# A change to a kernel

A Trainium2 kernel in raw Bass. Each change is traced through the code before it is run; then its result is given, and at the end why.

## The inputs

From the reference program:

~~~python
kernel_name = 'mk_adaln_attn_ffn_d1_seqx_r8_0cfcb1'
~~~

The reference program's inputs, by name, type and shape:

~~~text
x: float32 [8, 128, 128]
cond_1024: float32 [8, 128]
L0_cond_Wx: float32 [128, 128]
L0_cond_Wh: float32 [128, 128]
L0_cond_b: float32 [128]
L0_attn_latent_w: float32 [128, 36]
L0_attn_latent_b: float32 [36]
L0_attn_Wd_w: float32 [16, 128, 36]
L0_attn_Wd_b: float32 [16, 36]
L0_attn_out_w: float32 [576, 128]
L0_attn_out_b: float32 [128]
L0_cond2_conv_b: float32 [128]
L0_cond2_Wp: float32 [128, 128]
L0_cond2_bp: float32 [128]
L0_cond2_Ws: float32 [128, 64]
L0_cond2_bs: float32 [64]
L0_cond2_A_log: float32 [64]
L0_cond2_dt_log: float32 [64]
L0_cond2_Wo: float32 [64, 128]
L0_cond2_bo: float32 [128]
L0_ffn_Wqkv: float32 [6, 128, 3072]
L0_ffn_q_scale: float32 [6, 64]
L0_ffn_k_scale: float32 [6, 64]
L0_ffn_Wo: float32 [6, 1024, 128]
L0_ffn_ln_g: float32 [6, 128]
L0_ffn_ln_b: float32 [6, 128]
L0_ffn_W1: float32 [6, 128, 682]
L0_ffn_b1: float32 [6, 682]
L0_ffn_W2: float32 [6, 341, 128]
L0_ffn_b2: float32 [6, 128]
~~~

## The kernel

This version passes the check below. Parts that the changes do not touch are left out, as marked.

~~~python
from contextlib import ExitStack
import concourse.bass as bass
import numpy as np
from concourse import mybir
ALU = mybir.AluOpType
ACT = mybir.ActivationFunctionType
AX_X = mybir.AxisListType.X
F32 = mybir.dt.float32
BF16 = mybir.dt.bfloat16
F32R = mybir.dt.float32r
I32 = mybir.dt.int32
P = 128
NB = 8
T = 128
D = 128
MASKED = -1e30
AH, AL = 16, 36
ODD = 64
SN = 64
DEPTH, FH, FD, WIN = 6, 16, 64, 32
INNER = FH * FD
FI = 341
# ... lines 23 to 29 stand in the diff
TANH_N = (-2.76076847742355e-16, 2.00018790482477e-13, -8.60467152213735e-11, 5.12229709037114e-08,
          1.48572235717979e-05, 6.37261928875436e-04, 4.89352455891786e-03)
TANH_Q = (1.19825839466702e-06, 1.18534705686654e-04, 2.26843463243900e-03, 4.89352518554385e-03)
# ... lines 33 to 35 left out
REST_BANKS_H, REST_BANKS_X = (2, 3), (4, 6)
# ... lines 37 to 42 left out
def constants():
    half = np.arange(0, FD, 2, dtype=np.float32)
    inv_freq = (1.0 / 10000.0 ** (half / FD)).astype(np.float32)
    t = np.arange(T, dtype=np.float32)
    freqs = t[:, None] * inv_freq[None, :]
    base = ((half + 0.4 * FD) / (1.4 * FD)).astype(np.float32)
    power = (t - T // 2) / np.float32(WIN // 2)
# ... lines 50 to 56 stand in the diff
    window = np.where((i < j) | (i > j + WIN), MASKED, 0.0)
    shift = (j == i + 1).astype(np.float32)
    return {
# ... lines 60 to 69 left out
def heads_of(tile, n, d=FD):
    return tile.rearrange("p (h d) -> p h d", d=d)
def program(nc, A, out):
    ctx = ExitStack()
    with ctx:
        def sb(name, shape, dt=F32):
            return ctx.enter_context(nc.sbuf_tensor(name, shape, dt))
        def sem(name):
            return ctx.enter_context(nc.semaphore(name))
        bank = ctx.enter_context(nc.psum_tensor("bank", [P, 8, BANK], F32))
# ... lines 80 to 109 left out
        w1 = sb("w1", [D, 2, 2 * FI])
        b1 = sb("b1", [P, 2, 2 * FI])
# ... lines 112 to 115 left out
        qk_scale = sb("qk_scale", [P, 2, DEPTH, FD])
        rope_l = sb("rope_l", [P, DEPTH, 4, FD])
# ... lines 118 to 120 left out
        X = sb("X", [P, NB, D])
# ... lines 122 to 124 left out
        prob = sb("prob", [P, FH * T])
        probT = sb("probT", [P, FH, T])
        att = sb("att", [P, INNER])
        attT = sb("attT", [P, 8, T])
        qT = sb("qT", [P, 8, T])
# ... lines 130 to 136 stand in the diff
        x1T = sb("x1T", [D, 2, NB - 1 + T])
        gate_z = sb("gate_z", [SN, NB * T + 2])
        gate_zb = gate_z[:, 0:NB * T].rearrange("p (b t) -> p b t", t=T)
# ... lines 140 to 150 left out
        ss = sb("ss", [P, 4, 8])
        rs = sb("rs", [P, 4, 8])
        halfs = sb("halfs", [P, 8])
        eps = sb("eps", [P, 1])
        warm = sb("warm", [P, 2])
        qk = sb("qk", [P, 4, BANK])
        xm = sb("xm", [P, 2, D])
# ... lines 158 to 162 left out
        xnT = sb("xnT", [D, T])
# ... lines 164 to 171 left out
        def own(which, *shape):
            size, at = int(np.prod(shape)), own_at[which]
# ... lines 174 to 215 left out
        ring = nc.dram_tensor('diag_ring', (RING, P, 2, NB, D), F32, kind='Internal').ap()
# ... lines 217 to 290 left out
        warm_ready = sem("warm_ready")
        xs_ready = sem("xs_ready")
        xT_ready = sem("xT_ready")
        xsT_ready = sem("xsT_ready")
        qkv_ready = sem("qkv_ready")
        sq_ready = sem("sq_ready")
# ... lines 297 to 318 stand in the diff
        sh_ready = sem("sh_ready")
        st_link = sem("st_link")
        var_ready = sem("var_ready")
# ... lines 322 to 324 left out
        xnT_copied = sem("xnT_copied")
        hg_ready = sem("hg_ready")
# ... lines 327 to 333 left out
        x_ready = sem("x_ready")
# ... lines 335 to 348 left out
        def value(eng, x):
            return x if isinstance(x, int) else eng.snap(x)
        def place(eng, unit):
            return value(eng, unit % NB), value(eng, unit // NB), value(eng, (unit // NB) % 2)
        def one(tile, n):
            return tile[:, n] if isinstance(n, int) else tile[:, bass.ds(n, 1)].rearrange(
                "p a n -> p (a n)")
# ... lines 356 to 360 left out
        def _(sp):
# ... lines 362 to 371 left out
            for n, name in enumerate(("L0_ffn_q_scale", "L0_ffn_k_scale")):
                sp.dma_start(qk_scale[:, n].rearrange("p l d -> p (l d)"),
                             over_rows(A[name].rearrange("l d -> (l d)"), DEPTH * FD)).then_inc(in_const, 16)
# ... lines 375 to 410 left out
            def send_diagonals_x(step, slot):
                for d in range(2):
                    src = x_part[d][:, step, :] if isinstance(step, int) else x_part[d][:, bass.ds(step, 1), :].rearrange(
                        "p a n -> p (a n)")
                    dst = bass.AP(ring.tensor, (slot * P * 2 + d) * NB * D, [[2 * NB * D + 1, P], [D, NB], [1, 1]])
# ... lines 416 to 454 left out
            for layer in range(2, DEPTH):
                sp.wait_ge(in_w, LAYER_LOADS * layer)
                sp.wait_ge(x_ready, NB * layer)
# ... lines 458 to 462 left out
        def _(pool):
# ... lines 464 to 487 left out
            pool.memset(kv_aug[:], 1.0).then_inc(pool_up, 1)
            pool.wait_ge(in_const, IN_CONST)
# ... lines 490 to 496 stand in the diff
            pool.memset(xsT[:], 0.0)
            pool.memset(decay[:], 1.0).then_inc(pool_up, 1)
            pool.wait_ge(pool_up, 2)
            pool.memset(decay[:, :, 0:1], 0.0)
            for layer in range(DEPTH):
                for n in range(2):
                    pool.tensor_tensor(rope_l[:, layer, 2 * n:2 * n + 2, :], rope[:, 2 * n:2 * n + 2, :],
                                       qk_scale[:, n, layer, :].unsqueeze(1).to_broadcast([P, 2, FD]), ALU.mult)
            pool.wait_ge(cond_ready, 1)
            for k in range(NB):
                pool.tensor_scalar(conv_w[:, k, :], wp[:], condT[:, k:k + 1], None, ALU.mult)
            def triangle(n, src, half, done):
                rows = slice(4 * half, 4 * half + 4)
                pool.tensor_tensor(tri[n][:, rows, :], upto[:].unsqueeze(1).to_broadcast([P, 4, D]),
                                   src[:, rows].unsqueeze(2).to_broadcast([P, 4, D]), ALU.mult).then_inc(done, 1)
            def place_sums_x(half, count):
# ... lines 513 to 515 left out
                pool.tensor_tensor(adds[1][:, rows, :, 1], src,
                                   offset[:, 0:1].unsqueeze(2).to_broadcast([P, 4, D]), ALU.add)
                pool.tensor_scalar(adds[1][:, rows, 0:D - 1, 2], src[:, :, 0:D - 1], -1.0, OFFSET, ALU.mult, ALU.add).then_inc(
                    sum_placed[1], 1)
            def diagonal(n, d, half, values, done):
                rows = slice(4 * half, 4 * half + 4)
                pool.tensor_tensor(diag[n][:, d, rows, :], eye[:].unsqueeze(1).to_broadcast([P, 4, D]),
                                   values.unsqueeze(2).to_broadcast([P, 4, D]), ALU.mult).then_inc(done, 1)
            def minus_h(count):
                pool.wait_ge(guess_placed, count)
                pool.tensor_tensor(adds[0][:, 0:4, 0:D - 1, 2], adds[0][:, 0:4, 0:D - 1, 1],
                                   signs[:, 1:2].unsqueeze(2).to_broadcast([P, 4, D - 1]), ALU.mult).then_inc(minus_placed[0], 1)
# ... lines 528 to 530 left out
            pool.tensor_scalar(minus_eye, eye[:], -1.0, None, ALU.mult).then_inc(rnn_const, 1)
# ... lines 532 to 538 left out
            with pool.Fori(0, T) as t:
                this, two = value(pool, t + 1), value(pool, 2 * t)
# ... lines 541 to 560 left out
            pool.tensor_tensor(x_tok[:], x_tok[:], outb[:].unsqueeze(1).to_broadcast([P, NB, D]),
                               ALU.add).then_inc(pool_up, 1)
            def keep(i, par, new, mid, old, ahead):
                if mid:
                    pool.wait_ge(a_x1, value(pool, i))
                    pool.tensor_copy(one(X1, value(pool, i - 1)), x1s[:, 1 - par, :]).then_inc(a_kept, 1)
            slots(pool, NB, 3, keep)
            def slot(i, par, new, score, mid, old, ahead):
                def link(ins, semaphore, count):
# ... lines 570 to 589 stand in the diff
                def norm():
                    half = place(pool, i - 2)[2]
                    pool.wait_ge(var_ready, i - 1)
                    link(pool.tensor_tensor(rstd[:, 0:1], mv[:, 1:2], eps[:], ALU.add), ln_link, i - 1)
# ... lines 594 to 603 stand in the diff
        @block.scalar
        def _(act):
            act.wait_ge(xT_pe, 2)
            act.copy(xT[:, 0:T, 4:8].rearrange("c t b -> c b t"), heads_of(bank[:, 1, :], 4, T)).then_inc(xT_sb, 1)
            act.wait_ge(bp_pe, 1)
            act.activation(bpc[:], bank[:, 3, 0:1], ACT.Identity, bias=bp[:], scale=1.0).then_inc(bpc_ready, 1)
            def lower_h():
                for n in range(4, 8):
                    ins = act.activation(diag[0][:, 1, n, :], eye[:], ACT.Copy, scale=part[:, 1, n:n + 1])
                ins.then_inc(diag_lower_h[1], 1)
            def triangle_mid():
                for n in (2, 3):
                    ins = act.activation(tri[0][:, n, :], upto[:], ACT.Copy, scale=h_now[:, n:n + 1])
                ins.then_inc(tri_h_mid, 1)
            def take_sums_x(half, count):
                sums_ = bank[:, SUM_BANKS_X[half], :]
                act.wait_ge(sum_ready[1], count)
                act.activation(guess_x[:, 4 * half:4 * half + 4, 1:], sums_.rearrange("p (n k) -> p n k", k=D),
                               ACT.Identity, bias=offset[:, 1:2], scale=1.0).then_inc(guessed, 1)
                act.activation(bank[:, REST_BANKS_X[half], :], sums_, ACT.Identity, bias=offset[:, 0:1],
                               scale=-1.0).then_inc(less_guess, 1)
            def place_guess_h(half, count):
                act.wait_ge(sum_ready[0], count)
                act.activation(adds[0][:, 4 * half:4 * half + 4, :, 1], bank[:, half, :].rearrange("p (n k) -> p n k", k=D),
                               ACT.Identity, bias=offset[:, 0:1], scale=1.0).then_inc(guess_placed, 1)
            def less_guess_of_h():
                act.activation(bank[:, REST_BANKS_H[1], :], bank[:, 1, :], ACT.Identity, bias=offset[:, 1:2],
                               scale=-1.0).then_inc(less_guess_h, 1)
            def place_minus_h():
                act.activation(adds[0][:, 4:8, 0:D - 1, 2],
                               bank[:, 1, :].rearrange("p (n k) -> p n k", k=D)[:, :, 0:D - 1], ACT.Identity,
                               bias=offset[:, 1:2], scale=-1.0).then_inc(minus_placed[1], 1)
# ... lines 636 to 654 left out
            with act.Fori(0, T) as t:
                this, two = value(act, t + 1), value(act, 2 * t)
# ... lines 657 to 675 left out
            def latent(i, par, new, mid, old, ahead):
                i = value(act, i)
                four = value(act, 4 * i)
                two = value(act, 2 * i)
                def exp(n, sub):
                    act.wait_ge(a_sub, sub)
                    act.activation(prob[:, 1024 * n:1024 * n + 1024], prob[:, 1024 * n:1024 * n + 1024], ACT.Exp,
                                   scale=float(D // AH) ** -0.5).then_inc(a_exp, 1)
                def probs(c):
                    act.wait_ge(a_pT, four + (c - 3))
                    act.copy(probT[:, 4 * c:4 * c + 4, :], heads_of(bank[:, 4 + c % 2, :], 4, T)).then_inc(a_pTe, 1)
                if new:
                    act.wait_ge(a_kv, i + 1)
                    act.activation(kvT[:, par, :], bank[0:ODD + AL, 7, 0:T], ACT.Identity, bias=latb[:],
                                   scale=1.0).then_inc(a_kvT, 1)
                if mid:
                    exp(1, two)
                if new:
                    act.wait_ge(a_kn, i + 1)
                    act.copy(kv_aug[:, par, 0:AL], bank[:, 7, T:T + AL]).then_inc(a_kna, 1)
# ... lines 696 to 698 left out
                if old:
                    act.wait_ge(a_x1T, i - 1)
                    act.copy(x1T[:, par, NB - 1:], bank[:, 1, 0:T]).then_inc(a_x1Te, 1)
# ... lines 702 to 706 left out
                if old:
# ... lines 708 to 711 left out
                    act.activation(one(gate_c, b), bank[SN:2 * SN, 0, 0:T], ACT.Tanh, bias=bpc[SN:2 * SN, :],
                                   scale=1.0).then_inc(g_pre, 1)
                if mid:
                    act.wait_ge(a_zT, two - 1)
                    act.copy(attT[:, 0:3, :], heads_of(bank[:, 4, 0:3 * T], 3, T)).then_inc(a_zTe, 1)
                    act.wait_ge(a_zT, two)
                    act.copy(attT[:, 3, :], bank[:, 5, 0:T])
                    act.copy(attT[0:64, 4, :], bank[0:64, 5, T:2 * T]).then_inc(a_zTe, 1)
# ... lines 720 to 725 left out
            act.activation(gate_e[:], gate_e[:], ACT.Exp, scale=-1.0).then_inc(g_a, 1)
            act.wait_ge(g_a, 2)
            act.activation(gate_e[:], gate_e[:], ACT.Ln, bias=1.0).then_inc(g_a, 1)
            def bring(unit, par):
                act.wait_ge(x_ready, unit + 1)
                act.copy(xs[:, par, :], one(X, place(act, unit)[0])).then_inc(xs_ready, 1)
            def shifted(unit, par):
                act.wait_ge(xT_ready, unit + 1)
                act.copy(xsT[0:64, par, :], bank[0:64, 4, 0:T])
                act.copy(xsT[64:128, par, 1:T], bank[64:128, 4, 0:T - 1]).then_inc(xsT_ready, 1)
            def slot(i, par, new, score, mid, old, ahead):
                i = value(act, i)
                four = value(act, 4 * i)
                two = value(act, 2 * i)
                def square(c):
                    act.wait_ge(qkv_ready, value(act, 6 * i) + (c + 1))
                    if c >= 2 or score:
                        act.wait_ge(ss_ready, four + (c - 1))
                    act.activation(sq[:, c % 2, :], bank[:, c % 2, :], ACT.Square).then_inc(sq_ready, 1)
# ... lines 745 to 769 stand in the diff
                    layer = place(act, i - 3)[1]
# ... lines 771 to 815 stand in the diff
            act.wait_ge(warm_ready, 1)
            slots(act, UNITS, 4, slot)
        @block.vector
        def _(dve):
# ... lines 820 to 822 left out
            dve.tensor_copy(xT[:, 0:T, 0:4].rearrange("c t b -> c b t"), heads_of(bank[:, 0, :], 4, T)).then_inc(xT_sb, 1)
# ... lines 824 to 833 left out
            for link in (2, 3):
                dve.memset(fix_keep[:, :, :, link:10:3], 1.0)
# ... lines 836 to 848 left out
            def open_step(this):
                dve.wait_ge(h_made, this)
                dve.tensor_copy(h_now[:], h_own).then_inc(h_static, 1)
                dve.tensor_tensor(tri[0][:, 0:2, :], upto[:].unsqueeze(1).to_broadcast([P, 2, D]),
                                  h_own[:, 0:2].unsqueeze(2).to_broadcast([P, 2, D]), ALU.mult).then_inc(tri_h_first, 1)
                n_u = upper(part[:, 0, :], h_own)
                after(n_u)
                dve.tensor_tensor(part[:, 1, :], h_own, part[:, 0, :], ALU.subtract).then_inc(split_h, 1)
            def difference_h(half, count):
                sums_ = bank[:, half, :].rearrange("p (n k) -> p n k", k=D)
                dst = bank[:, REST_BANKS_H[half], :].rearrange("p (n k) -> p n k", k=D)
# ... lines 860 to 862 left out
                dve.scalar_tensor_tensor(out=dst[:, :, 1:], in0=sums_[:, :, 0:D - 1], scalar=-OFFSET, in1=placed[:, :, 1:],
                                         op0=ALU.add, op1=ALU.subtract).then_inc(diff_ready, 1)
# ... lines 865 to 872 left out
            def tanh():
# ... lines 874 to 898 left out
                num, den = f_guess[:, :, 1, 3], f_guess[:, :, 2, 3]
# ... lines 900 to 952 left out
            with dve.Fori(0, T // UNROLL) as turn:
                count[0] = 0
                dve.sem_clear(rnn_op)
                for u in range(UNROLL):
                    t = UNROLL * turn + u
                    this, two = value(dve, t + 1), value(dve, 2 * t)
# ... lines 959 to 978 left out
            def maxima(n, ready, done_max, done_sub, count):
                scores = bank[:, 2:4, :].rearrange("p a (h t) -> p (a h) t", t=T)
                dve.wait_ge(ready, count + 1)
                dve.tensor_reduce(mx[:, n, :], scores, AX_X, ALU.max).then_inc(done_max, 1)
                dve.wait_ge(done_max, count + 1)
                dve.tensor_tensor(prob[:, 1024 * n:1024 * n + 1024].rearrange("p (h t) -> p h t", t=T), scores,
                                  mx[:, n, :].unsqueeze(2).to_broadcast([P, 8, T]), ALU.subtract).then_inc(done_sub, 1)
            def latent(i, par, new, mid, old, ahead):
                i = value(dve, i)
                if new:
                    for c in (0, 1):
                        dve.wait_ge(a_q, 2 * i + (c + 1))
                        dve.tensor_tensor(qT[0:ODD + AL, 4 * c:4 * c + 4, :], heads_of(bank[0:ODD + AL, c, :], 4, T),
                                          wdb[:, 4 * c:4 * c + 4].unsqueeze(2).to_broadcast([ODD + AL, 4, T]),
                                          ALU.add).then_inc(a_qT, 1)
                    maxima(0, a_s, a_mx, a_sub, 2 * i)
                if mid:
                    for c in (0, 1):
                        y = bank[:, 6 + c, 0:8 * (AL + 1)].rearrange("p (h d) -> p h d", d=AL + 1)
                        rd = rden[:, 8 * c:8 * c + 8]
                        dve.wait_ge(a_pv, 2 * i + (c - 1))
                        dve.reciprocal(rd, y[:, :, AL]).then_inc(a_rd, 1)
                        dve.wait_ge(a_rd, 2 * i + (c - 1))
                        dve.tensor_tensor(att[:, 8 * c * AL:8 * (c + 1) * AL].rearrange("p (h d) -> p h d", d=AL),
                                          y[:, :, 0:AL], rd.unsqueeze(2).to_broadcast([P, 8, AL]),
                                          ALU.mult).then_inc(a_norm, 1)
                if new:
                    maxima(1, a_s, a_mx, a_sub, 2 * i + 1)
                if mid:
# ... lines 1008 to 1011 left out
                    dve.tensor_tensor(x1s[:, 1 - par, :], bank[:, 6, 0:D], one(x_tok, j), ALU.add).then_inc(a_x1, 1)
# ... lines 1013 to 1016 left out
            def link(ins):
                last[0] += 1
                ins.then_inc(g_v, 1)
                dve.wait_ge(g_v, last[0])
            dve.wait_ge(g_a, 1)
            link(dve.tensor_scalar(gate_z[:], gate_z[:], 0.0, None, ALU.max))
            dve.wait_ge(g_a, 3)
            link(dve.tensor_tensor(gate_z[:], gate_z[:], gate_e[:], ALU.add))
            rate, dt = gate_z[:, NB * T:NB * T + 1], gate_z[:, NB * T + 1:NB * T + 2]
            link(dve.tensor_scalar(small[:, 0:1], rate, dt, None, ALU.mult))
            link(dve.tensor_scalar(small[:, 1:2], small[:, 0:1], -1.0, 1.0, ALU.mult, ALU.add))
            dve.tensor_scalar(decay[:], decay[:], small[:, 1:2], None, ALU.mult)
            flat_u = gate_u[:].rearrange("p b t -> p (b t)")
            link(dve.scalar_tensor_tensor(out=gate_e[:, 0:NB * T], in0=gate_z[:, 0:NB * T], scalar=dt, in1=flat_u,
                                          op0=ALU.mult, op1=ALU.mult))
            link(dve.tensor_tensor_scan(flat_u, decay[:].rearrange("p b t -> p (b t)"), gate_e[:, 0:NB * T], 0.0,
                                        ALU.mult, ALU.add))
            link(dve.tensor_tensor(gate_c[:], gate_c[:], gate_u[:], ALU.mult))
            dve.tensor_copy(small[:, 2:3], small[:, 1:2]).then_inc(g_y, 1)
            for c in (0, 1):
                dve.wait_ge(g_out, c + 1)
                dve.tensor_tensor(X[:, 4 * c:4 * c + 4, :], heads_of(bank[:, c, :], 4, D),
                                  bo2[:].unsqueeze(1).to_broadcast([P, 4, D]), ALU.add).then_inc(x_ready, NB // 2)
            def slot(i, par, new, score, mid, old, ahead):
                i = value(dve, i)
# ... lines 1042 to 1100 stand in the diff
                    both = value(dve, i - 1)
# ... lines 1102 to 1111 stand in the diff
                    dve.tensor_scalar(xn[:, 64:128], bank[:, 6, 0:64], mv[:, 0:1], rstd[:, 1:2], ALU.subtract,
                                      ALU.mult).then_inc(xn_ready, 1)
            slots(dve, UNITS, 4, slot)
            dve.wait_ge(a_kept, NB)
            dve.wait_ge(x_ready, NB + UNITS)
            dve.tensor_tensor(o_fin[:], X[:], X1[:], ALU.add).then_inc(fin_ready, 1)
        @block.tensor
        def _(pe):
# ... lines 1120 to 1127 left out
            def times(dst, n, w, d, a, b):
                return pe.matmul(dst, w_part[:, n, w], diag[n][:, d, a:b, :].rearrange("p n k -> p (n k)"),
# ... lines 1130 to 1142 left out
            def rests_x(half, count, landed):
                a, b = 4 * half, 4 * half + 4
                at = bank[:, REST_BANKS_X[half], :]
# ... lines 1146 to 1167 left out
            with pe.Fori(0, T) as t:
                this, two = value(pe, t + 1), value(pe, 2 * t)
# ... lines 1170 to 1198 left out
            def transposed(dst, src, cols, n, done):
                for m in range(n):
                    ins = pe.transpose(dst[:, m * T:(m + 1) * T], src[:, cols + m * P:cols + (m + 1) * P], eye[:])
                ins.then_inc(done, 1)
            def prob_block(h):
                return 1024 * (h // 8) + 512 * (h % 2) + P * (h % 8 // 2)
            def probs_transposed(c, done):
                for m in range(4):
                    at = prob_block(4 * c + m)
                    ins = pe.transpose(bank[:, 4 + c % 2, m * T:(m + 1) * T], prob[:, at:at + P], eye[:])
                ins.then_inc(done, 1)
# ... lines 1210 to 1212 left out
            def scores(n, q, k, width, done):
# ... lines 1214 to 1219 left out
            def latent(i, par, new, mid, old, ahead):
                later = not isinstance(i, int) or i >= 3
                i = value(pe, i)
                four = value(pe, 4 * i)
                two = value(pe, 2 * i)
                def probs(c):
                    pe.wait_ge(a_exp, two + (c // 2 - 1))
                    if c >= 2:
                        pe.wait_ge(a_pTe, four + (c - 5))
                    elif old:
                        pe.wait_ge(a_zTe, two + (c - 3))
                    probs_transposed(c, a_pT)
                def all_scores(n):
                    if n == 1 or mid:
                        pe.wait_ge(a_sub, two + n)
                    mask(0)
                    pe.wait_ge(a_qT, two + (n + 1))
                    scores(n, qT, lambda rows, m: kvT[rows, par, :], AL, a_s)
# ... lines 1238 to 1288 left out
                if mid:
                    pe.wait_ge(a_norm, two)
                    transposed(bank[:, 4, :], att, 0, 3, a_zT)
                    pe.transpose(bank[:, 5, 0:T], att[:, 384:512], eye[:])
                    pe.transpose(bank[0:64, 5, T:2 * T], att[:, 512:576], eye[:]).then_inc(a_zT, 1)
                if mid:
                    pe.wait_ge(a_zTe, two)
# ... lines 1296 to 1315 left out
            def turn(unit, par):
                pe.wait_ge(xs_ready, unit + 1)
                pe.transpose(bank[:, 4, 0:T], xs[:, par, :], eye[:]).then_inc(xT_ready, 1)
            def slot(i, par, new, score, mid, old, ahead):
                first = isinstance(i, int) and i <= 3
                i = value(pe, i)
                four = value(pe, 4 * i)
                two = value(pe, 2 * i)
                if new:
                    _, layer, half = place(pe, i)
                    pe.wait_ge(in_w, LAYER_LOADS * layer + LAYER_LOADS)
                    w = one(qkv_w, half)
                    pe.wait_ge(xsT_ready, i + 1)
                def project(c):
                    at = (0, INNER, BANK, INNER + BANK, 2 * INNER, 2 * INNER + BANK)[c]
                    if c >= 2:
                        pe.wait_ge(rot_ready, four + (c - 1))
                    elif score:
                        pe.wait_ge(v_ready, two + (c - 1))
# ... lines 1335 to 1396 stand in the diff
                        ins = pe.matmul(bank[:, 6, 0:D], attT[:, m, :], wo_j[:, :, m, :].rearrange("p a n -> p (a n)"),
                                        start=(m == 0), stop=(m == 7))
                    ins.then_inc(o_ready, 1)
# ... lines 1400 to 1411 left out
                if old:
                    half_k = place(pe, i - 3)[2]
                    w1_k, w2_k = one(w1, half_k), w2[:, bass.ds(half_k, 1)]
# ... lines 1415 to 1473 stand in the diff
_INS = ["x", "cond_1024", "L0_cond_Wx", "L0_cond_Wh", "L0_cond_b", "L0_attn_latent_w", "L0_attn_latent_b",
        "L0_attn_Wd_w", "L0_attn_Wd_b", "L0_attn_out_w", "L0_attn_out_b", "L0_cond2_conv_b", "L0_cond2_Wp",
        "L0_cond2_bp", "L0_cond2_Ws", "L0_cond2_bs", "L0_cond2_A_log", "L0_cond2_dt_log", "L0_cond2_Wo",
# ... lines 1477 to 1492 left out
~~~

## The check

Each version is built for the chip and then run in the instruction-level simulator with its race detector on. The run must end, and the outputs must be finite and agree with the reference within bounds. A version can fail by a data race, a semaphore race, a deadlock, NaN or inf, wrong values, a read of memory that it has not written, or a refusal by the build. The simulator fills memory that was never written with NaN and refuses most reads of bytes that still belong to an earlier tile.

## Change 1, to the kernel above

~~~diff
--- before.py
+++ after.py
@@ -23,7 +23,7 @@
 FI_CUTS = [(0, 128), (128, 256), (256, FI)]
 HALF = FD // 2
 UNITS = DEPTH * NB
-PV_CUTS = [(0, 6), (6, 11), (11, 16)]
+SCORE_SCALE = 8.0
 BANK = 512
 TANH_CLAMP = 7.99881172180175781
 SMALL_SQ = float(np.float32(0.0004) * np.float32(0.0004))
@@ -50,7 +50,7 @@
     scale = (base[None, :] ** power[:, None]).astype(np.float32)
     cos, sin = np.cos(freqs), np.sin(freqs)
     rot = [np.concatenate(a, 1) for a in (
-        (cos * scale, cos * scale), (sin * scale, -sin * scale),
+        (SCORE_SCALE * cos * scale, SCORE_SCALE * cos * scale), (SCORE_SCALE * sin * scale, -SCORE_SCALE * sin * scale),
         (cos / scale, cos / scale), (sin / scale, -sin / scale))]
     i, j = np.arange(T)[:, None], np.arange(T)[None, :]
     causal = np.where(i >= j, 0.0, MASKED)
@@ -130,7 +130,9 @@
         kT = sb("kT", [P, 8, T])
         mx = sb("mx", [P, 2, 8])
         rden = sb("rden", [P, FH])
-        v_aug = sb("v_aug", [P, 2, FH, FD + 1])
+        less_mx = sb("less_mx", [P, 2, 8])
+        den = sb("den", [P, 2, 8])
+        v_tok = sb("v_tok", [P, 2, FH, FD])
         kvT = sb("kvT", [ODD + AL, 2, T])
         kv_aug = sb("kv_aug", [P, 2, AL + 1])
         x1s = sb("x1s", [P, 2, D])
@@ -297,22 +299,24 @@
         rot_ready = sem("rot_ready")
         ss_ready = sem("ss_ready")
         rot_sum = sem("rot_sum")
+        rs_ready = sem("rs_ready")
         ln_link = sem("ln_link")
         qk_ready = sem("qk_ready")
         v_ready = sem("v_ready")
-        qkT_ready = sem("qkT_ready")
-        qkT_copied = sem("qkT_copied")
+        qkT_ready = [sem("qT_ready"), sem("kT_ready")]
+        qkT_copied = [sem("qT_copied"), sem("kT_copied")]
         s_ready = sem("s_ready")
         s_max = sem("s_max")
+        s_less = sem("s_less")
         s_sub = sem("s_sub")
-        s_exp = sem("s_exp")
-        pT_ready = sem("pT_ready")
-        pT_copied = sem("pT_copied")
-        pv_ready = sem("pv_ready")
-        pv_den = sem("pv_den")
-        att_ready = sem("att_ready")
-        attT_ready = sem("attT_ready")
-        attT_copied = sem("attT_copied")
+        s_exp = [sem("s_exp%d" % n) for n in range(2)]
+        s_den = sem("s_den")
+        s_rden = [sem("s_rden%d" % n) for n in range(2)]
+        p_ready = sem("p_ready")
+        pT_ready = [sem("pT_ready%d" % n) for n in range(2)]
+        pT_copied = [sem("pT_copied%d" % n) for n in range(2)]
+        attT_ready = [sem("attT_ready%d" % n) for n in range(2)]
+        attT_copied = [sem("attT_copied%d" % n) for n in range(2)]
         o_ready = sem("o_ready")
         xm_ready = sem("xm_ready")
         xmb_ready = sem("xmb_ready")
@@ -490,7 +494,6 @@
             pool.tensor_copy(masks[:], masks32[:])
             pool.wait_ge(in_x, 64)
             pool.tensor_copy(eye16[:], eye[:])
-            pool.memset(v_aug[:], 1.0)
             pool.memset(halfs[:], -0.5)
             pool.memset(eps[:], 1e-5)
             pool.memset(x1T[:], 0.0)
@@ -570,20 +573,22 @@
                     ins.then_inc(semaphore, 1)
                     pool.wait_ge(semaphore, count)
                 i = value(pool, i)
-                def chunk(c):
+                def rotated(c):
                     pool.wait_ge(rot_ready, four + (c + 1))
                     if score:
-                        pool.wait_ge(qkT_ready, four + (c - 3))
+                        pool.wait_ge(qkT_ready[c % 2], value(pool, 2 * i + (c // 2 - 1)))
                     o, c_, s_ = (r.rearrange("p (h s d) -> p h s d", s=2, d=HALF)
                                  for r in (qk[:, c, :], rot_c[:, c % 2, :], rot_s[:, c % 2, :]))
                     pool.tensor_tensor(o, c_, s_[:, :, ::-1, :], ALU.add).then_inc(rot_sum, 1)
+                def unit_length(c):
+                    eight = value(pool, 8 * i)
                     heads_summed = value(pool, four + (c + 1))
                     pool.wait_ge(pool_up, 1)
                     pool.wait_ge(ss_ready, heads_summed)
-                    link(pool.tensor_scalar(rs[:, c, :], ss[:, c, :], 1e-24, None, ALU.max),
-                         rot_sum, twelve + (3 * c + 2))
+                    link(pool.tensor_scalar(rs[:, c, :], ss[:, c, :], 1e-24, None, ALU.max), rs_ready, eight + (2 * c + 1))
                     link(pool.tensor_tensor(rs[:, c, :], rs[:, c, :], halfs[:, 0:8], ALU.pow),
-                         rot_sum, twelve + (3 * c + 3))
+                         rs_ready, eight + (2 * c + 2))
+                    pool.wait_ge(rot_sum, four + (c + 1))
                     pool.tensor_tensor(heads_of(qk[:, c, :], 8), heads_of(qk[:, c, :], 8),
                                        rs[:, c, :].unsqueeze(2).to_broadcast([P, 8, FD]),
                                        ALU.mult).then_inc(qk_ready, 1)
@@ -594,10 +599,10 @@
                     pool.tensor_tensor(rstd[:, 1:2], rstd[:, 0:1], halfs[:, 0:1], ALU.pow).then_inc(rstd_ready, 1)
                     pool.tensor_tensor(xmb[:, par, :], xm[:, par, :], one(b2, half), ALU.add).then_inc(xmb_ready, 1)
                 if new:
-                    twelve = value(pool, 12 * i)
                     four = value(pool, 4 * i)
                     for c in range(4):
-                        chunk(c)
+                        rotated(c)
+                        unit_length(c)
                 if mid:
                     norm()
             slots(pool, UNITS, 4, slot)
@@ -745,25 +750,38 @@
                 def values(c):
                     act.wait_ge(qkv_ready, value(act, 6 * i) + (c + 5))
                     if mid:
-                        act.wait_ge(pv_ready, 3 * i - 3)
-                    act.copy(v_aug[:, par, 8 * c:8 * c + 8, 0:FD], heads_of(bank[:, c, :], 8)).then_inc(v_ready, 1)
-                def exp(n, sub):
-                    act.wait_ge(s_sub, sub)
-                    act.activation(prob[:, 1024 * n:1024 * n + 1024], prob[:, 1024 * n:1024 * n + 1024], ACT.Exp,
-                                   scale=8.0).then_inc(s_exp, 1)
+                        act.wait_ge(attT_ready[c], i - 1)
+                    act.copy(v_tok[:, par, 8 * c:8 * c + 8, :], heads_of(bank[:, c, :], 8)).then_inc(v_ready, 1)
                 def probs(c):
-                    act.wait_ge(pT_ready, four + (c - 7))
-                    act.copy(probT[:, 4 * c:4 * c + 4, :], heads_of(bank[:, 4 + c % 2, :], 4, T)).then_inc(pT_copied, 1)
+                    act.wait_ge(pT_ready[c % 2], two + (c // 2 - 3))
+                    act.copy(probT[:, 4 * c:4 * c + 4, :], heads_of(bank[:, 4 + c % 2, :], 4, T)).then_inc(
+                        pT_copied[c % 2], 1)
                 def turned(c):
-                    act.wait_ge(qkT_ready, four + (c - 3))
+                    act.wait_ge(qkT_ready[c % 2], two + (c // 2 - 1))
                     dst = (qT, kT)[c % 2]
                     h = 4 * (c // 2)
-                    act.copy(dst[:, h:h + 4, :], heads_of(bank[:, 4 + c % 2, :], 4, T)).then_inc(qkT_copied, 1)
+                    act.copy(dst[:, h:h + 4, :], heads_of(bank[:, 4 + c % 2, :], 4, T)).then_inc(qkT_copied[c % 2], 1)
+                def exp_of_rows():
+                    act.wait_ge(s_sub, i)
+                    act.activation(prob[:, 0:1024], prob[:, 0:1024], ACT.Exp).then_inc(s_exp[0], 1)
+                def exp_of_heads():
+                    act.wait_ge(s_less, i)
+                    for h in range(8):
+                        at = (h % 4) * T
+                        ins = act.activation(prob[:, 1024 + h * T:1024 + (h + 1) * T], bank[:, 2 + h // 4, at:at + T],
+                                             ACT.Exp, bias=less_mx[:, 1, h:h + 1], scale=1.0,
+                                             accum_out=den[:, 1, h:h + 1])
+                    ins.then_inc(s_exp[1], 1)
+                def attended(c):
+                    act.wait_ge(attT_ready[c], i - 1)
+                    act.copy(attT[:, 4 * c:4 * c + 4, :], heads_of(bank[:, 4 + c, :], 4, T)).then_inc(attT_copied[c], 1)
                 if new:
                     square(0)
                 if score:
+                    turned(1)
                     turned(0)
-                    turned(1)
+                if ahead:
+                    bring(i + 1, 1 - par)
                 if new:
                     square(1)
                 if old:
@@ -771,45 +789,44 @@
                     act.wait_ge(xnT_ready, i - 2)
                     act.activation(xnT[:], bank[:, 6, 0:T], ACT.Identity, scale=ln_g[:, bass.ds(layer, 1)],
                                    bias=ln_b[:, bass.ds(layer, 1)]).then_inc(xnT_copied, 1)
+                act.wait_ge(warm_ready, two + 1)
+                act.activation(warm[:, 1:2], warm[:, 0:1], ACT.Gelu).then_inc(warm_ready, 1)
                 if mid:
                     probs(0)
                     probs(1)
-                    exp(1, two - 2)
-                if score:
-                    turned(2)
-                    turned(3)
                 if new:
                     square(2)
-                if mid:
-                    probs(2)
-                    probs(3)
-                if score:
-                    exp(0, two - 1)
-                if new:
-                    square(3)
-                act.wait_ge(warm_ready, two + 1)
-                act.activation(warm[:, 1:2], warm[:, 0:1], ACT.Gelu).then_inc(warm_ready, 1)
-                if new:
-                    values(0)
                 if old:
                     act.wait_ge(gate_ready, i - 2)
                     act.activation(gate_g[:], gate_in[:], ACT.Gelu).then_inc(gelu_ready, 1)
+                if score:
+                    turned(3)
+                    turned(2)
+                act.wait_ge(warm_ready, two + 2)
+                act.activation(warm[:, 1:2], warm[:, 0:1], ACT.Exp).then_inc(warm_ready, 1)
+                if mid:
+                    probs(3)
+                if new:
+                    square(3)
+                if mid:
+                    probs(2)
+                if score:
+                    exp_of_rows()
+                if mid:
+                    attended(1)
+                    attended(0)
+                if new:
+                    values(0)
                 if ahead:
-                    bring(i + 1, 1 - par)
-                if mid:
-                    for c in (0, 1):
-                        act.wait_ge(attT_ready, two + (c - 3))
-                        act.copy(attT[:, 4 * c:4 * c + 4, :], heads_of(bank[:, 4 + c, :], 4, T)).then_inc(attT_copied, 1)
+                    shifted(i + 1, 1 - par)
                 if old:
                     act.wait_ge(hgT_ready, i - 2)
                     act.copy(hgT[:, 0:2, :], heads_of(bank[:, 7, 0:2 * T], 2, T))
                     act.copy(hgT[0:FI - 256, 2, :], bank[0:FI - 256, 7, 2 * T:3 * T]).then_inc(hgT_copied, 1)
-                if ahead:
-                    shifted(i + 1, 1 - par)
+                if score:
+                    exp_of_heads()
                 if new:
                     values(1)
-                act.wait_ge(warm_ready, two + 2)
-                act.activation(warm[:, 1:2], warm[:, 0:1], ACT.Exp).then_inc(warm_ready, 1)
             bring(0, 0)
             shifted(0, 0)
             act.copy(warm[:], eye[:, 0:2]).then_inc(warm_ready, 1)
@@ -1042,59 +1059,80 @@
                 four = value(dve, 4 * i)
                 if new:
                     layer = place(dve, i)[1]
-                    twelve = value(dve, 12 * i)
                 def rotate(c):
                     head = heads_of(bank[:, c % 2, :], 8)
                     dve.wait_ge(sq_ready, four + (c + 1))
                     if c >= 2 or score:
-                        dve.wait_ge(rot_sum, twelve + (3 * c - 5))
+                        dve.wait_ge(rot_sum, four + (c - 1))
                     for n, dst in ((0, rot_c), (1, rot_s)):
                         table = rope_l[:, bass.ds(layer, 1), 2 * (c % 2) + n, :]
                         ins = dve.tensor_tensor(heads_of(dst[:, c % 2, :], 8), head, table.to_broadcast([P, 8, FD]),
                                                 ALU.mult)
                     ins.then_inc(rot_ready, 1)
                     dve.tensor_reduce(ss[:, c, :], heads_of(sq[:, c % 2, :], 8), AX_X, ALU.add).then_inc(ss_ready, 1)
-                def normalise(c):
-                    a, b = PV_CUTS[c]
-                    o = bank[:, 6 + c % 2, 0:(b - a) * (FD + 1)].rearrange("p (h d) -> p h d", d=FD + 1)
-                    rd = rden[:, a:b]
-                    three = 3 * i + (c - 5)
-                    dve.wait_ge(pv_ready, three)
-                    dve.reciprocal(rd, o[:, :, FD]).then_inc(pv_den, 1)
-                    dve.wait_ge(pv_den, three)
-                    dve.tensor_tensor(heads_of(att[:, a * FD:b * FD], b - a), o[:, :, 0:FD],
-                                      rd.unsqueeze(2).to_broadcast([P, b - a, FD]), ALU.mult).then_inc(att_ready, 1)
-                if mid:
-                    maxima(1, s_ready, s_max, s_sub, 2 * i - 3)
+                scores = bank[:, 2:4, :].rearrange("p a (h t) -> p (a h) t", t=T)
+                def rows_of(n):
+                    return prob[:, 1024 * n:1024 * n + 1024].rearrange("p (h t) -> p h t", t=T)
+                def maximum(n, done):
+                    dve.wait_ge(s_ready, two + (n - 1))
+                    dve.tensor_reduce(less_mx[:, n, :], scores, AX_X, ALU.max, negate=True).then_inc(done, 1)
+                def subtract():
+                    dve.wait_ge(s_max, i)
+                    dve.tensor_tensor(rows_of(0), scores, less_mx[:, 0, :].unsqueeze(2).to_broadcast([P, 8, T]),
+                                      ALU.add).then_inc(s_sub, 1)
+                def denominators():
+                    dve.wait_ge(s_exp[0], i)
+                    dve.tensor_reduce(den[:, 0, :], rows_of(0), AX_X, ALU.add).then_inc(s_den, 1)
+                def reciprocals(n):
+                    if n == 0:
+                        dve.wait_ge(s_den, i)
+                    else:
+                        dve.wait_ge(s_exp[1], i)
+                    dve.reciprocal(rden[:, 8 * n:8 * n + 8], den[:, n, :]).then_inc(s_rden[n], 1)
+                def normalise(n):
+                    dve.wait_ge(s_rden[n], i)
+                    dve.tensor_tensor(rows_of(n), rows_of(n),
+                                      rden[:, 8 * n:8 * n + 8].unsqueeze(2).to_broadcast([P, 8, T]),
+                                      ALU.mult).then_inc(p_ready, 1)
+                two = value(dve, 2 * i)
+                if old:
+                    batch_k, _, half_k = place(dve, i - 3)
+                    bias = one(b1, half_k)
+                if mid:
+                    mine = xm[:, par, :]
                 if new:
                     rotate(0)
                     rotate(1)
-                if score:
-                    maxima(0, s_ready, s_max, s_sub, 2 * i - 2)
-                if new:
-                    rotate(2)
-                if mid:
-                    normalise(0)
-                    normalise(1)
-                    normalise(2)
-                if new:
-                    rotate(3)
-                if old:
-                    batch_k, _, half_k = place(dve, i - 3)
-                    bias = one(b1, half_k)
+                if old:
                     count = value(dve, 2 * i - 5)
                     dve.wait_ge(hg_ready, count)
                     dve.tensor_tensor(gate_in[:], bank[:, 7, 0:FI], bias[:, FI:2 * FI], ALU.add).then_inc(gate_ready, 1)
+                if score:
+                    maximum(0, s_max)
+                    subtract()
+                if old:
                     dve.wait_ge(hg_ready, count + 1)
                     dve.tensor_tensor(bank[:, 6, 0:FI], bank[:, 6, 0:FI], bias[:, 0:FI], ALU.add).then_inc(val_ready, 1)
+                if new:
+                    rotate(2)
+                if score:
+                    maximum(1, s_less)
                 if old:
                     dve.wait_ge(val_ready, i - 2)
                     dve.wait_ge(gelu_ready, i - 2)
                     dve.tensor_tensor(hg[:], bank[:, 6, 0:FI], gate_g[:], ALU.mult).then_inc(mul_ready, 1)
-                if mid:
-                    mine = xm[:, par, :]
+                if score:
+                    denominators()
+                if new:
+                    rotate(3)
+                if score:
+                    reciprocals(0)
+                if mid:
                     dve.wait_ge(o_ready, i - 1)
                     dve.tensor_tensor(mine, bank[:, 6, 0:D], one(X, place(dve, i - 2)[0]), ALU.add).then_inc(xm_ready, 1)
+                if score:
+                    normalise(0)
+                if mid:
                     dve.wait_ge(sh_ready, i - 1)
                     dve.bn_stats(stats[:, 0, :], mine[:, 0:64])
                     dve.bn_stats(stats[:, 1, :], bank[:, 6, 0:64]).then_inc(st_link, 1)
@@ -1102,10 +1140,14 @@
                     dve.wait_ge(ones_ready, 1)
                     dve.wait_ge(st_link, both)
                     dve.bn_aggr(mv[:], stats[:].rearrange("p a n -> p (a n)")).then_inc(var_ready, 1)
+                if score:
+                    reciprocals(1)
                 if old:
                     dve.wait_ge(y_ready, i - 2)
                     dve.wait_ge(xmb_ready, i - 2)
                     dve.tensor_tensor(one(X, batch_k), bank[:, 7, 0:D], xmb[:, 1 - par, :], ALU.add).then_inc(x_ready, 1)
+                if score:
+                    normalise(1)
                 if mid:
                     dve.wait_ge(rstd_ready, i - 1)
                     dve.tensor_scalar(xn[:, 0:64], mine[:, 0:64], mv[:, 0:1], rstd[:, 1:2], ALU.subtract, ALU.mult)
@@ -1335,62 +1377,53 @@
                     pe.matmul(bank[:, c % 2, :], xsT[:, par, :], w[:, at:at + BANK], start=True,
                               stop=True).then_inc(qkv_ready, 1)
                 def probs(c):
-                    if c % 2 == 0:
-                        pe.wait_ge(s_exp, two + (c // 2 - 3))
+                    pe.wait_ge(p_ready, two + (c // 2 - 3))
                     if score:
-                        pe.wait_ge(qkT_copied, four + (c - 3))
+                        pe.wait_ge(qkT_copied[c % 2], two + (c // 2 - 1))
                     elif c < 2:
-                        pe.wait_ge(attT_copied, two + (c - 5))
+                        pe.wait_ge(attT_copied[c], i - 2)
                     else:
-                        pe.wait_ge(pT_copied, four + (c - 9))
-                    probs_transposed(c, pT_ready)
+                        pe.wait_ge(pT_copied[c % 2], two - 3)
+                    probs_transposed(c, pT_ready[c % 2])
                 def turn_qk(c):
                     pe.wait_ge(qk_ready, four + (c - 3))
-                    if c < 2 and old:
-                        pe.wait_ge(attT_copied, two + (c - 5))
-                    elif c >= 2 and mid:
-                        pe.wait_ge(pT_copied, four + (c - 9))
-                    elif c >= 2 or mid:
-                        pe.wait_ge(qkT_copied, four + (c - 5))
-                    transposed(bank[:, 4 + c % 2, :], qk[:, c, :], 0, 4, qkT_ready)
+                    if c >= 2 and mid:
+                        pe.wait_ge(pT_copied[c % 2], two - 3)
+                    elif c >= 2:
+                        pe.wait_ge(qkT_copied[c % 2], two - 1)
+                    elif old:
+                        pe.wait_ge(attT_copied[c], i - 2)
+                    transposed(bank[:, 4 + c % 2, :], qk[:, c, :], 0, 4, qkT_ready[c % 2])
                 def masked(n):
-                    if n == 1 or mid:
-                        pe.wait_ge(s_sub, two + (n - 2))
+                    if n == 1:
+                        pe.wait_ge(s_sub, i)
+                    elif mid:
+                        pe.wait_ge(s_exp[1], i - 1)
                     mask(1)
                 def all_scores(n):
-                    pe.wait_ge(qkT_copied, four + (2 * n - 2))
+                    for which in range(2):
+                        pe.wait_ge(qkT_copied[which], two + (n - 1))
                     scores(n, qT, lambda rows, m: kT[rows, m, :], FD, s_ready)
                 def values(c):
-                    a, b = PV_CUTS[c]
-                    pe.wait_ge(pT_copied, four + ((b + 3) // 4 - 8))
+                    pe.wait_ge(pT_copied[1 - c], two + (c - 3))
+                    pe.wait_ge(pT_copied[c], two - 2)
+                    pe.wait_ge(v_ready, two - 2)
+                    for m in range(4):
+                        for odd in (0, 1):
+                            h = 8 * c + 2 * m + odd
+                            ins = pe.matmul(bank[64 * odd:64 * odd + 64, 4 + c, m * T:(m + 1) * T], v_tok[:, par, h, :],
+                                            probT[:, h, :], start=True, stop=True)
+                    ins.then_inc(attT_ready[c], 1)
+                def widen(c):
                     if c == 0:
-                        if old:
-                            pe.wait_ge(xnT_copied, i - 2)
-                        pe.wait_ge(v_ready, two - 2)
-                    if c == 1 and not first:
+                        pe.wait_ge(xnT_copied, i - 2)
                         pe.wait_ge(x_ready, i + 5)
-                    if c == 2:
-                        pe.wait_ge(att_ready, 3 * i - 5)
-                    for h in range(a, b):
-                        ins = pe.matmul(bank[:, 6 + c % 2, (h - a) * (FD + 1):(h - a + 1) * (FD + 1)],
-                                        probT[:, h, :], v_aug[:, par, h, :], start=True, stop=True)
-                    ins.then_inc(pv_ready, 1)
-                def widen():
-                    pe.wait_ge(xnT_copied, i - 2)
-                    for c in (0, 1):
-                        if mid:
-                            pe.wait_ge(att_ready, 3 * i + (c - 4))
-                        elif c == 0:
-                            pe.wait_ge(x_ready, i + 5)
-                        pe.matmul(bank[:, 7 - c, 0:FI], xnT[:], w1_k[:, (1 - c) * FI:(2 - c) * FI],
-                                  start=True, stop=True).then_inc(hg_ready, 1)
-                def turn_att(c):
-                    pe.wait_ge(att_ready, 3 * i - 3)
-                    pe.wait_ge(pT_copied, four + (c - 5))
-                    transposed(bank[:, 4 + c, :], att, 512 * c, 4, attT_ready)
+                    pe.matmul(bank[:, 7 - c, 0:FI], xnT[:], w1_k[:, (1 - c) * FI:(2 - c) * FI],
+                              start=True, stop=True).then_inc(hg_ready, 1)
                 def attention_out():
                     wo_j = o_w[:, bass.ds(place(pe, i - 2)[2], 1)]
-                    pe.wait_ge(attT_copied, two - 2)
+                    for c in range(2):
+                        pe.wait_ge(attT_copied[c], i - 1)
                     if old:
                         pe.wait_ge(mul_ready, i - 2)
                     for m in range(8):
@@ -1415,59 +1448,62 @@
                 if new:
                     project(0)
                 if score:
+                    turn_qk(1)
+                if new:
+                    project(1)
+                if score:
                     turn_qk(0)
-                    turn_qk(1)
-                if new:
-                    project(1)
                 if old:
                     pe.wait_ge(xn_ready, i - 2)
                     pe.transpose(bank[:, 6, 0:T], xn[:], eye[:]).then_inc(xnT_ready, 1)
                 if mid:
+                    probs(1)
                     probs(0)
-                    probs(1)
                 if score:
                     masked(0)
                     all_scores(0)
+                if old:
+                    widen(0)
+                if new:
+                    project(2)
+                if old:
+                    widen(1)
+                if score:
+                    turn_qk(3)
                     turn_qk(2)
-                    turn_qk(3)
-                if new:
-                    project(2)
+                if new:
+                    project(3)
+                if mid:
+                    probs(3)
+                if score:
+                    masked(1)
                 if mid:
                     probs(2)
-                    probs(3)
+                if score:
+                    all_scores(1)
+                if mid:
+                    values(1)
                     values(0)
-                    values(1)
-                if new:
-                    project(3)
-                if mid:
-                    values(2)
                 if new:
                     project(4)
                 if old:
-                    widen()
-                if mid:
-                    turn_att(0)
-                    turn_att(1)
-                if new:
-                    project(5)
-                if score:
-                    masked(1)
-                if old:
                     turn_hidden()
+                if ahead:
+                    if mid:
+                        pe.wait_ge(attT_copied[0], i - 1)
+                    elif score:
+                        pe.wait_ge(qkT_copied[0], two)
+                    turn(i + 1, 1 - par)
                 if mid:
                     attention_out()
-                if ahead:
-                    if score and not mid:
-                        pe.wait_ge(qkT_copied, four - 1)
-                    turn(i + 1, 1 - par)
                 if old:
                     narrow()
                 if mid:
                     pe.wait_ge(xm_ready, i - 1)
                     pe.matmul(bank[:, 6, 0:64], shift[:], xm[:, par, 64:128], start=True, stop=True).then_inc(
                         sh_ready, 1)
-                if score:
-                    all_scores(1)
+                if new:
+                    project(5)
             pe.wait_ge(x_ready, NB)
             turn(0, 0)
             slots(pe, UNITS, 4, slot)
~~~

### Trace

1. The hunks in order.
 - PV_CUTS goes and SCORE_SCALE = 8.0 arrives; the q tables of `rot` are multiplied by it.
 - `v_aug` becomes `v_tok`; `less_mx` and `den` are added.
 - Semaphores: `rs_ready`, `s_less`, `s_den`, `s_rden`, `p_ready` are new; `qkT_*`, `s_exp`, `pT_*`, `attT_*` become pairs; `pv_*` and `att_ready` go.
 - Pool: the v_aug memset goes; `chunk` splits into `rotated` and `unit_length`.
 - ACT: new exp functions, `attended`, a new order.
 - DVE: softmax normalises `prob` before the transpose; new order.
 - PE: `values` writes banks 4/5 already transposed; widen, turn and project(5) move.

2. Stages, taken from the counts: score from i=1, mid from 2, old from 3. Space: `v_aug` was 2·16·65·4 = 8320 bytes per partition. `v_tok` is 8192, `less_mx` 64, `den` 64, together 8320, so growth is zero.

3. Does the scale survive? Table index `2 * (c % 2) + n` gives q tables 0,1 for c even. Both q tables carry 8, and the norm comes from `sq` before rotation. The old `scale=8.0` on Exp is gone. The scores are therefore 8·q·k with the mask added, and the exponents match. The latent path keeps `mx` and its own scale.

4. Pool counts. `rot_sum` now rises once per chunk. DVE rotate(c) waits four+(c-1): c=0 in slot 5 needs 19, which is rotated(2) of unit 4, the last reader of rot_c[0]. `ss[:, 0]` of unit 4 was read by unit_length(0), which Pool had awaited through `rs_ready` before rotated(2). For c=2 the count 21 is rotated(0) of slot 5, later still. `rs_ready` rises by 8 per unit, targets eight+2c+1 and eight+2c+2. The multiply waits `rot_sum` four+(c+1), so the sum in `qk` has landed.

5. Overwriting `qk`: rotated(c) waits `qkT_ready[c % 2]` ≥ 2i+(c//2-1). In slot 5, c=0 needs 9. Eight come from slots 1-4 and turn_qk(0) makes the ninth; c=3 needs 10, from turn_qk(3). Each parity has its own semaphore, so PE order 1,0,3,2 cannot satisfy the wrong wait.

6. Banks 4/5 in a middle slot, i=5. turn_qk(0) waits `attT_copied[0]` ≥ 3, the attended(0) of slot 4. The later turn in bank 4 was copied by shifted, whose `xsT_ready` project(0) awaited. probs(0) waits `qkT_copied[0]` ≥ 9, turn_qk(2) waits `pT_copied[0]` ≥ 7, probs(2) waits `qkT_copied[0]` ≥ 10, values(0) waits `pT_copied[0]` ≥ 8, and turn waits `attT_copied[0]` ≥ 4. Each is the copy of the preceding tenant. Bank 5 follows the same chain without the turn.
 First trips: slot 1's turn waits `qkT_copied[0]` ≥ 2; slot 2's turn_qk(0) has no wait, but all_scores(1) in slot 1 had awaited both copies, and the turn's copy is again behind project(0). Last: slot 49 has no score, and probs(0) waits `attT_copied[0]` ≥ 47, made in slot 48.

7. Does values read finished data? values(0) uses heads 0-7, probT chunks 0 and 1: `pT_copied[0]` ≥ 8 and `pT_copied[1]` ≥ 7 in slot 5. values(1) needs both at 8. `v_ready` ≥ 8 covers unit 3, whose parity is that of slot 5. ACT overwrites that half of `v_tok` only after `attT_ready[c]` ≥ 4. All 64 columns are written by the two copies, so dropping the memset leaves no hole.

8. Layout and legality of `bank[64 * odd:64 * odd + 64, 4 + c, ...]`. The product is v.T @ probT, [64, 128], for h = 8c+2m+odd, so column block 4c+m holds heads 2m and 2m+1 of that half, as the old transpose of `att` did. Four blocks of 128 fp32 fill one 2 KiB bank. The Trainium skill's PSUM page says `first_mm` clears bits only in the quadrants written, and no data; nothing accumulates here. Output partition 64 is a legal column tile.

9. Scores in banks 2/3. masked(1) waits `s_sub` ≥ i, set after maximum(0) and subtract. exp_of_heads waits `s_less`, so DVE has left the banks. The next masked(0) waits `s_exp[1]` ≥ i-1, the last of eight ACT reads of the previous slot. ACT and DVE never meet in those banks.

10. Position order: `scores` flattens bank and column to 0-7, and exp_of_heads reads `2 + h // 4` at `(h % 4) * T`. `less_mx`, `den` and `rden` use the same positions, and `prob_block` alone maps to heads. The division commutes with the value product since each row belongs to one query.

11. Are `prob` and the statistics overwritten early? subtract writes prob[0:1024] after `s_ready` ≥ 2i-1, issued on PE behind probs(1), probs(0); the Trainium skill's TensorE page states matmuls complete in program order. exp_of_heads writes the upper half after ACT awaited `pT_ready` for probs 3 and 2. normalise increments `p_ready` twice per slot, and probs wait 2i-3 and 2i-2. `less_mx[:, 1]` is rewritten after DVE awaited `s_exp[1]`; `den[:, 1]` is rewritten only behind the next `s_less`, after the previous reciprocal was awaited through `s_rden[1]`. Does `accum_out` need `den` initialised? The ScalarE pages describe a sum along the free dimension output from the accumulator; whether its old destination contributes is not stated, but a plain per-row output is the natural reading. `negate=True` likewise must mean the negated maximum.

12. Banks 6/7. widen(0) waits `x_ready` ≥ i+5: at i=5, 10 means unit 1 has been stored, the last reader of bank 7. widen(1) overwrites bank 6 after `xnT_copied`, already awaited in widen(0). attention_out waits `mul_ready`, the last read of bank 6; the shift product waits `xm_ready`, and the next xn transpose waits `xn_ready`.

13. Deadlock, slot 5. DVE gate_in needs widen(0), which needs ACT's xnT copy, before any scaled work. PE masked(1) needs subtract, which needs only all_scores(0). ACT gelu needs gate_in. turned(3) follows gelu, and PE probs(3) waits on it. DVE maximum(1) needs all_scores(1), which needs turned(2). rotate(3) needs square(3), before exp_of_rows on ACT. PE turn needs attended(0), and shifted follows it. turn_hidden needs DVE's multiply, ahead of bn. exp_of_heads follows the hgT copy; reciprocals(1) follows bn_aggr, which needs the shift product and nothing from exp_of_heads. project(5) needs rotate(3), and values(1) on ACT is last. The next project(0) needs 2i+1 of `v_ready`. No edge points backwards.

14. Does the early bring collide? At i=5, bring(6) waits `x_ready` ≥ 7, already met by the first eight. `xs[1-par]` was read by turn(4), which shifted(4) awaited. shifted(6) overwrites `xsT` of unit 4 after values(1) of slot 4 awaited `qkv_ready` 30. `warm_ready` starts at 1 and gains 2 every slot, matching two+1 and two+2.

15. No fault survives. The riskiest new access is values(0) into bank 4 in the chain of transposes; `pe.wait_ge(pT_copied[c], two - 2)` closes its entry and `attT_copied[0]` its exit. What stays open is the builder's handling of `accum_out` and `negate`. The forecast is a pass.

Verdict before the run: it passes the check (chance of passing: 84 in 100).

### Result

The version passed the check.

## Why change 1 passed

A near version failed with a data race:

~~~text
RaceCondition: Single-core race (core 0)
READ(prob) without proper synchronization with prior op WRITE(prob) which is DVE instruction #5915, but this READ is only synchronized with DVE instructions through #5912.
Prior Instruction I-2618 : DVE TensorTensor wait:S[s_rden0]>=1 out=[dt.float32@prob_set:[[2048, 128], [1, 1024]]] in=[dt.float32@prob_set:[[2048, 128], [1, 1024]], dt.float32@rden_set:[[16, 128], [1, 8], [0, 128]]] op=AluOpType.mult  update:S[p_ready]++1
[cut]
~~~

From that version to this one:

~~~diff
--- before.py
+++ after.py
@@ -1378,6 +1378,5 @@
                               stop=True).then_inc(qkv_ready, 1)
                 def probs(c):
-                    if c % 2 == 0:
-                        pe.wait_ge(p_ready, two + (c // 2 - 3))
+                    pe.wait_ge(p_ready, two + (c // 2 - 3))
                     if score:
                         pe.wait_ge(qkT_copied[c % 2], two + (c // 2 - 1))
~~~

The easiest place to break is the first read of the normalised rows. PE now issues `probs(1)` before `probs(0)` and `probs(3)` before `probs(2)`, and `normalise` rewrites `prob` in place on DVE.

The near version waited on `p_ready` only under `if c % 2 == 0:`. The odd chunk of each pair therefore went first without that wait; its other wait, in a slot with scores, covers copies of k, not `prob`. By `prob_block`, chunk 1 lies in columns 0 to 1023, which `normalise(0)` writes.

The message names that write, I-2618: it waits `s_rden0` at 1, covers 1024 columns, and would raise `p_ready`. The reader is synchronised with DVE only through #5912, short of #5915. It is likely a transpose of `probs(1)` in slot 2; the message does not name it.

Here `pe.wait_ge(p_ready, two + (c // 2 - 3))` runs for every chunk. In slot 2, chunks 1 and 0 wait for 1, and chunks 3 and 2 for 2: the counts after `normalise(0)` and `normalise(1)` of slot 1.

The rule, that a cross-engine read needs proper synchronization with the prior write, is in the message, and the Trainium skill's overview has the engines synchronize through semaphores.

On a chip. No chip run of this version is shown, and a pass in the simulator leaves that open.

The trace in hindsight. Step 11 decided it: `normalise` raises `p_ready` twice per slot and the waits are 2i-3 and 2i-2. It did not link the unconditional wait to the reversed chunk order.

Step 6: "slot 2's turn_qk(0) has no wait" is false; it waits `qk_ready` at 8-3 = 5, and lacks only a wait for the bank.

Step 13: "subtract, which needs only all_scores(0)" is false; it also waits `s_max`, and its DVE queue places `gate_in` ahead, which needs `widen(0)`. No cycle follows, since PE issues `widen(0)` before `masked(1)`.

The bodies of `mask` and `scores` and the slot bounds rested on left-out lines. The result settles for the simulator that `accum_out` and `negate=True` build and give accepted values.

To carry over. When a change reverses the order of paired readers, check that the first one issued carries the producer wait; a wait guarded by index parity may then sit on the second.
